# A change to a kernel

A Trainium2 kernel in Tile for eight cores. Each change is traced through the code before it is run; then its result is given, and at the end why.

## The reference

~~~python
import numpy as np
import jax
import jax.numpy as jnp
def _softmax(x, axis=-1):
    return jax.nn.softmax(x, axis=axis)
def _gelu(x):
    return jax.nn.gelu(x, approximate=True)
def _silu(x):
    return jax.nn.silu(x)
def _sigmoid(x):
    return jax.nn.sigmoid(x)
def _layernorm(x, axis=-1, eps=1e-05):
    m = jnp.mean(x, axis=axis, keepdims=True)
    v = jnp.var(x, axis=axis, keepdims=True)
    return (x - m) / jnp.sqrt(v + eps)
def _scatter_add(tgt, idx, src, axis=0):
    return tgt.at[idx].add(src)
def _segment_sum(src, seg, n):
    return jax.ops.segment_sum(src, seg, n)
kernel_name = 'mk_adaln_d1_jaxref_r8_c0910b'
def setup_float32(seed: int=0):
    np.random.seed(seed)
    _w = jnp.asarray
    def _L0_attn_setup():
        import jax, jax.numpy as jnp
        import numpy as np
        NUM_HEADS = 16
        BASE = 10000.0
        def _rope(t, cos_t, sin_t):
            k_max = t.shape[-1] // 2
            tr = t.reshape(*t.shape[:-1], k_max, 2)
            x0, x1 = (tr[..., 0], tr[..., 1])
            out = jnp.stack([cos_t * x0 - sin_t * x1, sin_t * x0 + cos_t * x1], axis=-1)
            return out.reshape(t.shape)
        key = jax.random.key(0)
        ks = jax.random.split(key, 5)
        b, n, c = (4, 512, 128)
        return {'x': jax.random.normal(ks[0], (b, n, c), jnp.float32), 'W_qk': jax.random.normal(ks[1], (2 * c, c), jnp.float32) * 0.02, 'b_qk': jax.random.normal(ks[2], (2 * c,), jnp.float32) * 0.02, 'lepe_w': jax.random.normal(ks[3], (c, 1, 3), jnp.float32) * 0.1, 'lepe_b': jax.random.normal(ks[4], (c,), jnp.float32) * 0.02}
    _L0_attn_in = _L0_attn_setup()
    def _L0_ffn_setup():
        import jax, jax.numpy as jnp
        import numpy as np
        B, N, DIM = (2, 256, 128)
        HEADS, DIM_HEAD, EXPERTS = (8, 64, 8)
        SCALE = DIM_HEAD ** (-0.5)
        key = jax.random.key(0)
        ks = jax.random.split(key, 6)
        dim_inner = HEADS * DIM_HEAD
        return {'x': jax.random.normal(ks[0], (B, N, DIM), jnp.float32), 'w_q': jax.random.normal(ks[1], (DIM, dim_inner), jnp.float32) * 0.02, 'w_k': jax.random.normal(ks[2], (DIM, dim_inner), jnp.float32) * 0.02, 'w_gate': jax.random.normal(ks[3], (DIM, HEADS * EXPERTS), jnp.float32) * 0.02, 'value_experts': jax.random.normal(ks[4], (EXPERTS, HEADS, DIM, DIM_HEAD), jnp.float32) * 0.02, 'output_experts': jax.random.normal(ks[5], (EXPERTS, HEADS, DIM_HEAD, DIM), jnp.float32) * 0.02}
    _L0_ffn_in = _L0_ffn_setup()
    _L0_c = _w((lambda *s: np.random.randn(*s).astype(np.float32) * 0.05)(4, 128))
    _L0_wmod = _w((lambda *s: np.random.randn(*s).astype(np.float32) * 0.05)(128, 6 * 128) * 128 ** (-0.5))
    _d = {'L0_attn_x': _L0_attn_in['x'], 'L0_attn_W_qk': _L0_attn_in['W_qk'], 'L0_attn_b_qk': _L0_attn_in['b_qk'], 'L0_attn_lepe_w': _L0_attn_in['lepe_w'], 'L0_attn_lepe_b': _L0_attn_in['lepe_b'], 'L0_ffn_w_q': _L0_ffn_in['w_q'], 'L0_ffn_w_k': _L0_ffn_in['w_k'], 'L0_ffn_w_gate': _L0_ffn_in['w_gate'], 'L0_ffn_value_experts': _L0_ffn_in['value_experts'], 'L0_ffn_output_experts': _L0_ffn_in['output_experts'], 'L0_c': _L0_c, 'L0_wmod': _L0_wmod}
    _x0 = _d['L0_attn_x']
    _d['L0_attn_x'] = jax.random.normal(jax.random.fold_in(jax.random.key(0), 1), (4, 1024, 128), dtype=_x0.dtype)
    del _x0
    return _d
def reference_float32(L0_attn_x, L0_attn_W_qk, L0_attn_b_qk, L0_attn_lepe_w, L0_attn_lepe_b, L0_ffn_w_q, L0_ffn_w_k, L0_ffn_w_gate, L0_ffn_value_experts, L0_ffn_output_experts, L0_c, L0_wmod):
    def _L0_attn_ref(x, W_qk, b_qk, lepe_w, lepe_b):
        import jax, jax.numpy as jnp
        import numpy as np
        NUM_HEADS = 16
        BASE = 10000.0
        def _rope(t, cos_t, sin_t):
            k_max = t.shape[-1] // 2
            tr = t.reshape(*t.shape[:-1], k_max, 2)
            x0, x1 = (tr[..., 0], tr[..., 1])
            out = jnp.stack([cos_t * x0 - sin_t * x1, sin_t * x0 + cos_t * x1], axis=-1)
            return out.reshape(t.shape)
        b, n, c = x.shape
        h = NUM_HEADS
        d = c // h
        k_max = c // 2
        theta = 1.0 / BASE ** (jnp.arange(k_max, dtype=jnp.float32) / k_max)
        cos_t, sin_t = (jnp.cos(theta), jnp.sin(theta))
        qk = x @ W_qk.T + b_qk
        q = jax.nn.elu(qk[..., :c]) + 1.0
        k = jax.nn.elu(qk[..., c:]) + 1.0
        q_rope = _rope(q, cos_t, sin_t).reshape(b, n, h, d).transpose(0, 2, 1, 3)
        k_rope = _rope(k, cos_t, sin_t).reshape(b, n, h, d).transpose(0, 2, 1, 3)
        qh = q.reshape(b, n, h, d).transpose(0, 2, 1, 3)
        kh = k.reshape(b, n, h, d).transpose(0, 2, 1, 3)
        vh = x.reshape(b, n, h, d).transpose(0, 2, 1, 3)
        z = 1.0 / (jnp.einsum('bhnd,bhd->bhn', qh, kh.mean(axis=2)) + 1e-06)
        kv = jnp.einsum('bhnd,bhne->bhde', k_rope, vh) * (1.0 / n)
        attn = jnp.einsum('bhnd,bhde->bhne', q_rope, kv) * z[..., None]
        out = attn.transpose(0, 2, 1, 3).reshape(b, n, c)
        v_cn = x.transpose(0, 2, 1)
        pe = jax.lax.conv_general_dilated(v_cn, lepe_w, window_strides=(1,), padding=((1, 1),), feature_group_count=c, dimension_numbers=('NCH', 'OIH', 'NCH'))
        pe = pe + lepe_b[None, :, None]
        return out + pe.transpose(0, 2, 1)
    def _L0_ffn_ref(x, w_q, w_k, w_gate, value_experts, output_experts):
        import jax, jax.numpy as jnp
        import numpy as np
        B, N, DIM = (2, 256, 128)
        HEADS, DIM_HEAD, EXPERTS = (8, 64, 8)
        SCALE = DIM_HEAD ** (-0.5)
        b, n, _ = x.shape
        q = (x @ w_q).reshape(b, n, HEADS, DIM_HEAD).transpose(0, 2, 1, 3)
        k = (x @ w_k).reshape(b, n, HEADS, DIM_HEAD).transpose(0, 2, 1, 3)
        gates = jax.nn.sigmoid((x @ w_gate).reshape(b, n, HEADS, EXPERTS).transpose(0, 2, 1, 3))
        sel = jnp.argmax(gates, axis=-1)
        gm = jax.nn.one_hot(sel, EXPERTS, dtype=x.dtype) * gates
        values = jnp.einsum('bhne,ehdk,bnd->bhnk', gm, value_experts, x)
        sim = jnp.einsum('bhid,bhjd->bhij', q * SCALE, k)
        causal_mask = jnp.triu(jnp.ones((n, n), dtype=bool), 1)
        sim = jnp.where(causal_mask, jnp.finfo(sim.dtype).min, sim)
        attn = jax.nn.softmax(sim, axis=-1)
        out = jnp.einsum('bhij,bhjk->bhik', attn, values)
        out = jnp.einsum('bhne,ehkd,bhnk->bhnd', gm, output_experts, out)
        return out.sum(axis=1)
    x = L0_attn_x
    mod = (_silu(L0_c) @ L0_wmod).reshape(L0_c.shape[0], 6, 1, -1)
    sa, ca, ga, sb, cb, gb = (mod[:, 0], mod[:, 1], mod[:, 2], mod[:, 3], mod[:, 4], mod[:, 5])
    ga = (2 * (ga >= 0) - 1) * jnp.maximum(jnp.abs(ga), 0.25)
    gb = (2 * (gb >= 0) - 1) * jnp.maximum(jnp.abs(gb), 0.25)
    h = _layernorm(x, axis=-1) * (1 + ca) + sa
    x = x + ga * _L0_attn_ref(h, L0_attn_W_qk, L0_attn_b_qk, L0_attn_lepe_w, L0_attn_lepe_b)
    h = _layernorm(x, axis=-1) * (1 + cb) + sb
    x = x + gb * _L0_ffn_ref(h, L0_ffn_w_q, L0_ffn_w_k, L0_ffn_w_gate, L0_ffn_value_experts, L0_ffn_output_experts)
    return x
_drawn_inputs = setup_float32
def setup_float32(seed=0):
    import zlib
    import numpy as np
    out = dict(_drawn_inputs(seed))
    spreads = {}
    factors = {'L0_attn_W_qk': 8.0,
     'L0_attn_b_qk': 24.395,
     'L0_attn_lepe_b': 8.0,
     'L0_ffn_w_q': 8.0,
     'L0_ffn_w_k': 8.0,
     'L0_ffn_w_gate': 8.0,
     'L0_ffn_value_experts': 8.0,
     'L0_ffn_output_experts': 8.0}
    for name, (base, spread) in spreads.items():
        noise = np.random.default_rng([zlib.crc32(name.encode()), seed]).standard_normal(out[name].shape)
        drawn = base * np.exp(spread * noise) if base else spread * noise
        out[name] = jnp.asarray(drawn.astype(out[name].dtype))
    for name, factor in factors.items():
        out[name] = (out[name] * factor).astype(out[name].dtype)
    return out
def setup_inputs():
    return {k: jnp.asarray(v).astype(jnp.bfloat16) for k, v in setup_float32(0).items()}
def reference(**inputs):
    out = reference_float32(**{k: v.astype(jnp.float32) for k, v in inputs.items()})
    return jax.tree.map(lambda v: v.astype(jnp.bfloat16), out)
~~~

## The kernel

This version passes the check below. Parts that the changes do not touch are left out, as marked.

~~~python
from concourse import bass, mybir
from concourse.libnrt import (
    PhysicalAddress,
    get_dma_mask_from_physical,
    logical_to_physical_core_id,
)
AF = mybir.ActivationFunctionType
OP = mybir.AluOpType
AX = mybir.AxisListType
ET = mybir.EngineType
F32 = mybir.dt.float32
BF = mybir.dt.bfloat16
P = 128
T = 1024
NT = 8
NH = 4
BIG = 1.0e30
def input_shard_spec():
    return {
        "L0_attn_x": (("core_a", "core_b"), None, None),
        "L0_c": (("core_a", "core_b"), None),
        "L0_ffn_w_q": (None, "hbm"),
        "L0_ffn_w_k": (None, "hbm"),
        "L0_ffn_w_gate": (None, "hbm"),
        "L0_ffn_value_experts": (None, "hbm", None, None),
        "L0_ffn_output_experts": (None, "hbm", None, None),
    }
class Slot:
    def __init__(self, pool, tag, bufs, shape, dt, name):
        self.pool, self.tag, self.bufs = pool, tag, bufs
        self.shape, self.dt, self.name = shape, dt, name
        self.tile = None
    def __getitem__(self, idx):
        if self.tile is None:
            self.tile = self.pool.tile(self.shape, self.dt, name=self.name, tag=self.tag, bufs=self.bufs)
        return self.tile[idx]
class Op:
    __slots__ = ("fresh", "xfer", "gap", "e", "cost", "fn", "lat", "slots", "preds", "succs", "prio", "end", "n", "kind", "bias")
class Plan:
    LAT = {"PE": 0.17, "ACT": 0.12, "DVE": 0.12, "POOL": 0.12, "SP": 0.1}
    SELF = {"PE": 0.0, "ACT": 0.06, "DVE": 0.06, "POOL": 0.06, "SP": 0.0}
    def __init__(self):
        self.ops, self.writer, self.readers = [], {}, {}
        self.bias = 0.0
    def add(self, e, cost, fn, r=(), w=(), lat=0.0, kind=None, xfer=0.0):
        o = Op()
        o.xfer, o.gap, o.fresh = xfer, 0.0, []
# ... lines 48 to 64 left out
        for k in w:
            self.writer[k] = [o]
            self.readers[k] = []
        o.preds.pop(o, None)
        for p in o.preds:
            p.succs.append(o)
        self.ops.append(o)
        return o
    def order(self):
# ... lines 74 to 86 left out
        while ready:
            best, cands = None, []
            for o in ready:
                t = max(
                    [p.end + p.lat + (self.SELF if p.e == o.e else self.LAT)[p.e] for p in o.preds], default=0.0
                )
                ok, need = True, {}
                for s in o.slots:
                    if s not in owned:
                        fl = tags.setdefault(s.tag, [0.0] * s.bufs)
                        need[s.tag] = need.get(s.tag, 0) + 1
                        if len(fl) < need[s.tag]:
                            ok = False
                            break
                        t = max(t, sorted(fl)[need[s.tag] - 1] + 0.12)
                if not ok:
                    continue
                es = ("PE", "ACT", "DVE", "POOL") if o.kind == "all" else (o.e,)
# ... lines 105 to 140 left out
def ca(n, ptr=0):
    return 0.06 + 0.000833 * n + 0.09 * ptr
def cv(n, x=1, ps=False):
    return (0.125 if ps else 0.065) + n * 0.00104 / x
def cg(n):
    return 0.07 + 0.00195 * n
def cm(n, k=1):
    return k * max(0.04, n * 0.00055)
def kernel(tc, ins, outs):
    nc = tc.nc
    out = outs[0]
    V, A, G, TE = nc.vector, nc.scalar, nc.gpsimd, nc.tensor
# ... lines 153 to 160 left out
    ):
        def S(shape, dt, name):
            return cst.tile(shape, dt, name=name)
        def PS(tag, shape, dt, name):
            return Slot(ps, tag, {"s": 2, "v": 2, "o": 1}[tag], shape, dt, name)
        def W(shape, dt, name, tag=None, bufs=2):
            return Slot(wk, tag or name, bufs, shape, dt, name)
        def load(e, tile, src, key, xfer=0.1):
            eng = nc.sync if e == "SP" else nc.scalar
            op(e, 0.6, lambda: eng.dma_start(out=tile, in_=src), w=[key], lat=2.0, xfer=xfer)
        x_sb = S([P, NT, P], BF, "x_sb")
        xr = x_d[0].rearrange("(t p) c -> p t c", p=P)
        load("SP", x_sb[:, 0:4], xr[:, 0:4], "x0", 0.7)
        load("SP", x_sb[:, 4:8], xr[:, 4:8], "x1", 0.7)
        c_sb = S([P, 1], BF, "c_sb")
        load("ACT", c_sb[:], ins["L0_c"].rearrange("o c -> c o"), "c")
        wmod = S([P, 768], BF, "wmod")
        load("ACT", wmod[:], ins["L0_wmod"][:, :], "wmod", 0.6)
        wqk = S([P, 2, P], BF, "wqk")
        load("SP", wqk[:], ins["L0_attn_W_qk"].rearrange("(a p) c -> p a c", p=P), "wqk")
        bk_row = S([1, P], BF, "bk_row")
        load("SP", bk_row[:], ins["L0_attn_b_qk"][P : 2 * P].unsqueeze(0), "bk")
        bq = S([P, 1], BF, "bq")
        load("SP", bq[:], ins["L0_attn_b_qk"][0:P].unsqueeze(1), "bq")
        lw = S([P, 3], BF, "lw")
        load("SP", lw[:], ins["L0_attn_lepe_w"].rearrange("c o k -> c (o k)"), "lw")
        lb_row = S([1, P], BF, "lb_row")
        load("SP", lb_row[:], ins["L0_attn_lepe_b"][:].unsqueeze(0), "lb")
        wg = S([P, 32], BF, "wg")
        load("SP", wg[:], ins["L0_ffn_w_gate"][:, :], "wg")
        wq = S([P, 256], BF, "wq")
        load("SP", wq[:], ins["L0_ffn_w_q"][:, :], "wq")
        wkk = S([P, 256], BF, "wkk")
        load("SP", wkk[:], ins["L0_ffn_w_k"][:, :], "wkk")
        ve = S([P, 8, NH, 64], BF, "ve")
        load("SP", ve[:], ins["L0_ffn_value_experts"].rearrange("e h c k -> c e h k"), "ve", 2.9)
        oe0 = W([P, 8, 2, P], BF, "oe0", "om")
        for pr in range(2):
            op("SP", 0.6, lambda pr=pr: nc.sync.dma_start(
                out=oe0[:, :, pr, :],
                in_=ins["L0_ffn_output_experts"][:, 2 * pr : 2 * pr + 2].rearrange("e h k c -> (h k) e c")),
# ... lines 202 to 218 left out
        def mk_m16():
            G.memset(m16[:], 1.0)
            G.affine_select(out=m16[:], in_=m16[:], compare_op=OP.is_ge, fill=0.0, base=0,
                            pattern=[[-8, 16]], channel_multiplier=1)
            G.affine_select(out=m16[:], in_=m16[:], compare_op=OP.is_ge, fill=0.0, base=7,
                            pattern=[[8, 16]], channel_multiplier=-1)
        op("POOL", 0.4, mk_m16, w=["m16"])
        rowi = S([P, 8], F32, "rowi")
        def mk_rowi():
            for e in range(8):
                V.memset(rowi[:, e : e + 1], float(8 - e))
        op("DVE", 0.4, mk_rowi, w=["rowi"])
        ones2 = S([P, 2], BF, "ones2")
        def mk_ones2():
            V.memset(ones2[:], 0.0)
            V.memset(ones2[0:64, 0:1], 1.0)
            V.memset(ones2[64:128, 1:2], 1.0)
# ... lines 236 to 242 left out
        def ln_stats(src, tiles, mv, rs, nm, rkey):
            t0, n = tiles[0], len(tiles)
            st = W([P, n, 6], F32, f"st{n}")
            for i, t in enumerate(tiles):
                op("DVE", 0.2, lambda i=i, t=t: V.bn_stats(st[:, i, :], src(t)), r=[rkey(t)], w=[(st, i)])
            for i, t in enumerate(tiles):
                op("DVE", 0.075, lambda i=i, t=t: V.bn_aggr(mv[:, t, :], st[:, i, :]), r=[(st, i)], w=[(nm + "mv", t)])
            s = slice(t0, t0 + n)
            op("DVE", 0.07, lambda: V.tensor_scalar(rs[:, s], mv[:, s, 1], 1e-5, None, OP.add),
               r=[(nm + "mv", t) for t in tiles], w=[(nm + "rs", t0)])
            op("POOL", 0.35 + 0.16 * n, lambda: G.tensor_tensor(rs[:, s], rs[:, s], nhalf[:, s], OP.pow),
               r=[(nm + "rs", t0), "nhalf"], w=[(nm + "rs", t) for t in tiles])
# ... lines 255 to 261 left out
        op("DVE", 0.07, lambda: V.tensor_scalar(sg[:], th[:], 0.5, 0.5, OP.mult, OP.add), r=["th"], w=["sg"])
        scf = S([P, 1], F32, "scf")
        op("DVE", 0.07, lambda: V.tensor_tensor(scf[:], sg[:], c_sb[:], OP.mult), r=["sg", "c"], w=["scf"])
        sc = S([P, 2], BF, "sc")
        op("DVE", 0.07, lambda: V.tensor_copy(sc[:, 0:1], scf[:]), r=["scf"], w=["sc0"])
        op("DVE", 0.07, lambda: V.tensor_tensor(sc[:, 1:2], scf[:], sc[:, 0:1], OP.subtract), r=["scf", "sc0"], w=["sc1"])
        colp = PS("o", [P, 512], F32, "colp")
        def mm_col():
            for j in range(6):
                for i in range(2):
                    TE.matmul(colp[:, j : j + 1], lhsT=wmod[:, j * P : (j + 1) * P], rhs=sc[:, i : i + 1],
                              start=(i == 0), stop=(i == 1))
        op("PE", 0.5, mm_col, r=["wmod", "sc0", "sc1"], w=[colp])
        mcol = S([P, 6], F32, "mcol")
        op("DVE", 0.1, lambda: V.tensor_copy(mcol[:], colp[:, 0:6]), r=[colp], w=["mcol"])
        mc1 = S([P, 2], F32, "mc1")
        op("DVE", 0.07, lambda: V.tensor_scalar(mc1[:], mcol[:, 1:5:3], 1.0, None, OP.add), r=["mcol"], w=["mc1"])
        scb = S([P, 2, P], BF, "scb")
        op("DVE", 0.2, lambda: V.tensor_copy(scb[:], sc[:].unsqueeze(2).to_broadcast([P, 2, P])), r=["sc0", "sc1"], w=["scb"])
        rowp = PS("s", [P, 1024], F32, "rowp")
        def mm_row(c0, c1):
            for i in range(2):
                TE.matmul(rowp[:, c0:c1], lhsT=scb[:, i, :], rhs=wmod[:, c0:c1], start=(i == 0), stop=(i == 1))
# ... lines 285 to 289 left out
        def mk_bq():
            V.tensor_copy(bqf[:, 0:1], bq[:])
            V.tensor_scalar(bqf[:, 1:2], bq[:], 1.0, None, OP.add)
        op("DVE", 0.14, mk_bq, r=["bq"], w=["bqf"])
        wT = S([P, 2, P], BF, "wT")
        wps = PS("o", [P, 1024], BF, "wps")
        def tr_w():
            for a in range(2):
                TE.transpose(wps[:, a * P : (a + 1) * P], wqk[:, a, :], ident[:])
        op("PE", 0.22, tr_w, r=["wqk", "ident"], w=[wps])
        op("DVE", 0.2, lambda: V.tensor_copy(wT[:], wps[:, 0:256].rearrange("p (a c) -> p a c", a=2)), r=[wps], w=["wT"])
# ... lines 301 to 305 left out
                op("DVE", 0.22, lambda t=t: V.tensor_scalar(xh1[:, t, 0:P], x_sb[:, t, :], mv1[:, t, 0:1], rs1[:, t : t + 1],
                                                            OP.subtract, OP.mult),
                   r=[("amv", t), ("ars", t), f"x{hf}"], w=[("xh1", t)])
# ... lines 309 to 317 left out
                op("DVE", 0.7, lambda hs=hs, xtp=xtp: V.tensor_scalar(hT[:, hs], xtp[:, 0:512], mc1[:, 0:1], mcol[:, 0:1], OP.mult, OP.add),
                   r=hk, w=[("hT", hf)])
# ... lines 320 to 322 left out
        for hf in range(2):
# ... lines 324 to 327 left out
            def mm_k(hf=hf, kps=kps):
                for i in range(4):
                    t = 4 * hf + i
                    TE.matmul(kps[:, i, :], lhsT=hT[:, 1 + t * P : 1 + (t + 1) * P], rhs=wT[:, 1, :], start=False, stop=(i == 3))
            op("PE", 0.43, mm_k, r=[("hT", hf), "wT", kps], w=[kps])
            ke = W([P, 4, P], BF, "ke", "ex")
            op("ACT", 0.48, lambda ke=ke, kps=kps: A.activation(ke[:], kps[:], AF.Exp), r=[kps], w=[ke])
            op("DVE", 0.2, lambda ke=ke: V.tensor_scalar(ke[:], ke[:], 1.0, None, OP.min), r=[ke], w=[ke])
            op("DVE", 0.6, lambda s=s, ke=ke, kps=kps: V.scalar_tensor_tensor(kx[:, s, :], kps[:], 1.0, ke[:], OP.add, OP.max),
               r=[ke, kps], w=[("kx", hf)])
            def mm_kv(hf=hf):
                for t in range(4 * hf, 4 * hf + 4):
                    TE.matmul(kvp[:, 0:129], lhsT=kx[:, t, :], rhs=xh1[:, t, 0:129], start=(t == 0), stop=(t == NT - 1))
# ... lines 341 to 344 left out
        def graw():
            return rowp[:, 0:768].rearrange("p (j c) -> p j c", c=P)[:, 2:6:3, :]
        op("DVE", 0.33, lambda: V.tensor_scalar(g2[:], graw(), 0.0, 2.0, OP.is_ge, OP.mult), r=[(rowp, 0), (rowp, 1)], w=["g2"])
        op("DVE", 0.34, lambda: V.scalar_tensor_tensor(g1[:], g2[:], 1.0, graw(), OP.subtract, OP.mult),
           r=["g2", (rowp, 0), (rowp, 1)], w=["g1"])
        op("DVE", 0.2, lambda: V.tensor_scalar(g1[:], g1[:], 0.25, None, OP.max), r=["g1"], w=["g1"])
        op("DVE", 0.34, lambda: V.scalar_tensor_tensor(gab[:], g2[:], 1.0, g1[:], OP.subtract, OP.mult), r=["g1", "g2"], w=["gab"])
        ga_b, gb_b = gab[:, 0, :], gab[:, 1, :]
        gam = S([P, P], F32, "gam")
        op("DVE", 0.2, lambda: V.tensor_tensor(gam[:].rearrange("p (h e) -> p h e", e=8), ga_b.rearrange("p (h e) -> p h e", e=8),
                                               m16[:].unsqueeze(2).to_broadcast([P, 16, 8]), OP.mult), r=["gab", "m16"], w=["gam"])
        acoef = S([P, P], F32, "acoef")
        op("DVE", 0.2, lambda: V.scalar_tensor_tensor(acoef[:], rowp[:, P : 2 * P], 1.0, gam[:], OP.add, OP.mult),
           r=["gam", (rowp, 0)], w=["acoef"])
        bcoef = S([P, P], F32, "bcoef")
        op("DVE", 0.2, lambda: V.tensor_tensor(bcoef[:], rowp[:, 0:P], gam[:], OP.mult), r=["gam", (rowp, 0)], w=["bcoef"])
        dg = S([P, 3, P], BF, "dg")
        for j in range(3):
            op("DVE", 0.26, lambda j=j: V.scalar_tensor_tensor(dg[:, j, :], ident[:], lw[:, j : j + 1], ga_b, OP.mult, OP.mult),
               r=["ident", "lw", "gab"], w=[("dg", j)])
        lbg = S([1, P], BF, "lbg")
        op("DVE", 0.14, lambda: V.tensor_tensor(lbg[:], lb_row[:], gab[0:1, 0, :], OP.mult), r=["lb", "gab"], w=["lbg"])
        for hf in range(2):
# ... lines 368 to 372 left out
            op("ACT", 0.57, lambda qe=qe, qps=qps: A.activation(qe[:], qps[:], AF.Exp, bias=bqf[:, 0:1]), r=[qps, "bqf"], w=[qe])
            op("DVE", 0.2, lambda qe=qe: V.tensor_scalar(qe[:], qe[:], 1.0, None, OP.min), r=[qe], w=[qe])
            op("DVE", 0.66, lambda c=c, qe=qe, qps=qps: V.scalar_tensor_tensor(qx[:, c], qps[:], bqf[:, 1:2], qe[:], OP.add, OP.max),
               r=[qe, qps, "bqf"], w=[("qx", hf)])
        ksum = S([P, 1], F32, "ksum")
        op("DVE", 0.07, lambda: V.tensor_copy(ksum[:], kvp[:, P : P + 1]), r=[kvp], w=["ksum"])
        kvt = S([P, P], F32, "kvt")
        op("DVE", 0.2, lambda: V.tensor_tensor(kvt[:], kvp[:, 0:P], acoef[:], OP.mult), r=[kvp, "acoef"], w=["kvt"])
        kvb = S([P, P + 16], BF, "kvb")
        op("DVE", 0.2, lambda: V.tensor_scalar(kvb[:, P : P + 16], m16[:], ksum[:], None, OP.mult), r=["m16", "ksum"], w=["kvb1"])
        op("DVE", 0.2, lambda: V.scalar_tensor_tensor(kvb[:, 0:P], bcoef[:], ksum[:], kvt[:], OP.mult, OP.add),
           r=["bcoef", "ksum", "kvt"], w=["kvb0"])
        ident_f = S([P, P], F32, "ident_f")
        op("DVE", 0.14, lambda: V.tensor_copy(ident_f[:], ident[:]), r=["ident"], w=["ident_f"])
        half_i = S([P, P], BF, "half_i")
        op("DVE", 0.1, lambda: V.tensor_scalar(half_i[:], ident[:], 0.5, None, OP.mult), r=["ident"], w=["half_i"])
        wg_f = S([P, 32], BF, "wg_f")
        op("DVE", 0.1, lambda: V.tensor_copy(wg_f[:].rearrange("p (b a e) -> p a b e", a=2, b=2),
                                             wg[:].rearrange("p (a b e) -> p a b e", a=2, b=2)), r=["wg"], w=["wg_f"])
        gbq = S([P, P], BF, "gbq")
        op("DVE", 0.1, lambda: V.tensor_scalar(gbq[:], gb_b, 0.25, None, OP.mult), r=["gab"], w=["gbq"])
        vd = S([P, 3, 2, NH, 64], BF, "vd")
        for a in range(3):
# ... lines 396 to 399 left out
        for e in range(8):
            op("POOL", 0.6, lambda e=e: G.tensor_tensor(oe[:, e], oe0[:, e], gbq[:].unsqueeze(1).to_broadcast([P, 2, P]), OP.mult),
               r=[(oe0, 0), (oe0, 1), "gbq"], w=[("oe", e)])
        recv = [S([P, 8, 256], BF, f"recv{i}") for i in range(4)]
        for i in range(4):
            op("POOL", 0.9, lambda i=i: G.memset(recv[i][:].bitcast(F32), 0.0), w=[("recv", i)])
        x1 = S([P, NT, P], F32, "x1")
        x1b = S([P, NT, P], BF, "x1b")
# ... lines 408 to 413 left out
        gd = nc.dram_tensor("gate_rows", [P, T], BF)
# ... lines 415 to 425 left out
        def stage_b(tl):
# ... lines 427 to 434 left out
            def mm_pe(i, t):
                o = pe[:, i, :]
                TE.matmul(o, lhsT=ident[:], rhs=x_sb[:, t, :], start=True, stop=False)
                TE.matmul(o, lhsT=ones_r[:], rhs=lbg[:], start=False, stop=False)
                for j in range(3):
                    TE.matmul(o, lhsT=hT[:, t * P + j : t * P + j + P], rhs=dg[:, j, :], start=False, stop=(j == 2))
# ... lines 441 to 444 left out
            def mm_nd():
                for i, t in enumerate(tl):
                    TE.matmul(nd[:, 512 + 16 * i : 528 + 16 * i], lhsT=qx[:, t * P : (t + 1) * P], rhs=kvb[:, P : P + 16],
                              start=True, stop=True)
                for i, t in enumerate(tl):
                    TE.matmul(nd[:, i * P : (i + 1) * P], lhsT=qx[:, t * P : (t + 1) * P], rhs=kvb[:, 0:P], start=True, stop=True)
            op("PE", cm(P, n) + cm(16, n), mm_nd, r=[("qx", tl[0] // 4), "kvb0", "kvb1"], w=[nd])
            rz = W([P, 16 * n], F32, f"rz{n}")
            op("DVE", 0.1, lambda: V.tensor_scalar(rz[:], nd[:, 512 : 512 + 16 * n], 1024.0 * 1e-6, None, OP.add), r=[nd], w=[rz])
            op("DVE", 0.07 + 0.1 * n, lambda: V.reciprocal(rz[:], rz[:]), r=[rz], w=[rz])
            op("DVE", cv(w, 1, True), lambda: V.tensor_tensor(x1[:, s2, :].rearrange("p t (h e) -> p (t h) e", e=8),
# ... lines 456 to 458 left out
            op("DVE", cv(w, 1, True), lambda: V.tensor_tensor(x1[:, s2, :], x1[:, s2, :], pe[:], OP.add),
               r=[(pe, i) for i in range(n)] + [("x1", t) for t in tl], w=[("x1", t) for t in tl])
# ... lines 461 to 464 left out
                op("DVE", 0.26, lambda i=i, t=t: V.tensor_scalar(xh2[:, i, :], x1[:, t, :], mv2[:, t, 0:1], rs2[:, t : t + 1],
                                                                 OP.subtract, OP.mult),
                   r=[("x1", t), ("bmv", t), ("brs", t)], w=[(xh2, i)])
# ... lines 468 to 474 left out
            def mm_lg():
                for i, t in enumerate(tl):
                    TE.matmul(lgp[:, i, :], lhsT=h2[:, t * P : (t + 1) * P], rhs=wg_f[:], start=True, stop=False)
                    TE.matmul(lgp[:, i, :], lhsT=h2l[:, i * P : (i + 1) * P], rhs=wg_f[:], start=False, stop=True)
# ... lines 479 to 483 left out
            op("ACT", ca(8 * m), lambda: A.activation(gt[:], lgp[:].rearrange("p t (h e) -> p (t h) e", e=8), AF.Tanh, scale=0.5),
               r=[lgp], w=[gt])
            gx = W([P, m], F32, f"gx{n}")
            op("DVE", cv(8 * m), lambda: V.tensor_reduce(gx[:], gt[:], AX.X, OP.max), r=[gt], w=[gx])
            sq = W([P, m, 8], F32, f"sq{n}")
            op("DVE", cv(8 * m), lambda: V.tensor_tensor(sq[:], gt[:], gx[:].unsqueeze(2).to_broadcast([P, m, 8]), OP.is_ge),
               r=[gt, gx], w=[sq])
            op("DVE", cv(8 * m), lambda: V.tensor_tensor(sq[:], sq[:], rowi[:].unsqueeze(1).to_broadcast([P, m, 8]), OP.mult),
               r=[sq, "rowi"], w=[sq])
            sx = W([P, m], F32, f"sx{n}")
            op("DVE", cv(8 * m), lambda: V.tensor_reduce(sx[:], sq[:], AX.X, OP.max), r=[sq], w=[sx])
            oh = W([P, m, 8], F32, f"oh{n}")
            op("DVE", cv(8 * m), lambda: V.tensor_tensor(oh[:], sq[:], sx[:].unsqueeze(2).to_broadcast([P, m, 8]), OP.is_equal),
               r=[sq, sx], w=[oh])
            mp2 = mpad[:, s2].rearrange("p t h r -> p (t h) r")
            mpg = mpad[:, s2].rearrange("p t h r -> p (t h r)").rearrange("p (q s) -> p q s", s=64)
            mk = [("mpad", t) for t in tl]
            mpa = mpad[:, s2].rearrange("p t h r -> p t (h r)")[:, :, 104:116].rearrange("p t (h a) -> p t h a", a=3)
            def mk_a():
                o4 = oh[:].rearrange("p (t h) e -> p t h e", h=NH)
                V.tensor_tensor(mpa, o4[:, :, :, 1:4], o4[:, :, :, 5:8], OP.add)
            op("DVE", cv(3 * m), mk_a, r=[oh] + mk, w=[("mp", tl[0], 3)])
            op("DVE", cv(8 * m), lambda: V.scalar_tensor_tensor(
                mpg[:, :, 8:24], gt[:].rearrange("p (q a) e -> p q (a e)", a=2), 1.0,
                oh[:].rearrange("p (q a) e -> p q (a e)", a=2), OP.add, OP.mult), r=[gt, oh] + mk, w=[("mp", tl[0], 1)])
            mgv = mg[:, s2].rearrange("p t h b -> p (t h) b")
            m0 = W([P, m], F32, f"m0{n}")
            op("DVE", 0.08, lambda: V.tensor_scalar(m0[:], sx[:], 4.5, None, OP.is_ge), r=[sx], w=[m0])
            op("DVE", 0.08, lambda: V.scalar_tensor_tensor(mgv[:, :, 0], gx[:], 1.0, m0[:], OP.add, OP.mult), r=[gx, m0], w=[("mg0", c) for c in chs])
            op("DVE", 0.08, lambda: V.scalar_tensor_tensor(mgv[:, :, 1], gx[:], 1.0, mgv[:, :, 0], OP.add, OP.subtract),
               r=[gx] + [("mg0", c) for c in chs], w=[("mg1", c) for c in chs])
            mtp = PS("o", [P, 1024], BF, "mtp")
            def tr_m():
                for i, t in enumerate(tl):
                    TE.transpose(mtp[:, i * P : (i + 1) * P], mpad[:, t].rearrange("p h r -> p (h r)"), ident[:])
            op("PE", cm(P, n), tr_m, r=[("mp", tl[0], 1), ("mp", tl[0], 3)] + mk + ["ident"], w=[mtp])
            op("ACT", ca(w), lambda: A.activation(mT[:, cs], mtp[:, 0:w], AF.Copy), r=[mtp], w=[("mT", c) for c in chs])
            op("SP", 0.5, lambda: nc.sync.dma_start(out=gd[:, cs], in_=mT[:, cs]), r=[("mT", c) for c in chs],
               w=[("gd", c) for c in chs], lat=1.8, xfer=0.2)
            for c in chs:
                k2 = slice(256 * c, 256 * c + 256)
                for q in range(2):
                    op("SP", 0.5, lambda c=c, k2=k2, q=q: nc.sync.dma_start(
                        out=mh[c][:, 6 * q : 6 * q + 6], in_=gd[104 + 6 * q : 110 + 6 * q, k2].unsqueeze(0).to_broadcast([P, 6, 256])),
                       r=[("gd", c)], w=[(mh[c], q)], lat=1.9, xfer=1.15)
                for b in range(2):
                    op("SP", 0.5, lambda c=c, k2=k2, b=b: nc.sync.dma_start(
                        out=g2b[64 * b : 64 * b + 64, :, :, k2].rearrange("p a e t -> p (a e) t"),
                        in_=gd[64 * b + 8 : 64 * b + 24, k2].unsqueeze(0).to_broadcast([64, 16, 256])),
                       r=[("gd", c)], w=[("g2b", c, b)], lat=1.9, xfer=1.6)
            for c in chs:
                k2 = slice(256 * c, 256 * c + 256)
                pp = PS("s", [P, 4, 256], F32, "pp")
                def mm_qk(pp=pp, k2=k2):
                    for pr in range(2):
                        TE.matmul(pp[:, pr, :], lhsT=wq[:, pr * P : (pr + 1) * P], rhs=h2[:, k2], start=True, stop=True)
                    for pr in range(2):
                        TE.matmul(pp[:, 2 + pr, :], lhsT=wkk[:, pr * P : (pr + 1) * P], rhs=h2[:, k2], start=True, stop=True)
                op("PE", cm(1024), mm_qk, r=[("h2", c), "wq", "wkk"], w=[pp])
                op("ACT", ca(512), lambda pp=pp, k2=k2: A.activation(qT[:, :, k2], pp[:, 0:2, :], AF.Copy, scale=0.125), r=[pp], w=[("qT", c)])
                op("ACT", ca(512), lambda pp=pp, k2=k2: A.activation(kT[:, :, k2], pp[:, 2:4, :], AF.Copy), r=[pp], w=[("kT", c)])
                sqk = W([P, 4, 256], BF, "sqk", "sqk")
                op("ACT", ca(1024), lambda pp=pp, sqk=sqk: A.activation(sqk[:], pp[:], AF.Square), r=[pp], w=[sqk])
                nr = PS("o", [P, 2, 8], F32, "nr")
                def mm_nr(sqk=sqk, nr=nr):
                    for u in range(2):
                        for k in range(4):
                            TE.matmul(nr[:, u, 2 * k : 2 * k + 2], lhsT=sqk[:, k, u * P : (u + 1) * P], rhs=ones2[:],
                                      start=True, stop=True)
                op("PE", 0.25, mm_nr, r=[sqk, "ones2"], w=[nr])
                for u in range(2):
                    op("DVE", 0.08, lambda u=u, nr=nr: V.tensor_tensor(nmax[:], nmax[:], nr[:, u, :], OP.max), r=[nr, "nmax"], w=["nmax"])
            op("POOL", 0.1 + 0.0009 * w, lambda: G.tensor_copy(x1b[:, s2, :], x1[:, s2, :]), r=[("x1", t) for t in tl],
               w=[("x1b", t) for t in tl])
        def values(c):
            cs = slice(256 * c, 256 * c + 256)
            xm = W([P, 12, 256], BF, "xm")
            for q in range(2):
                op("DVE", cv(1536, 2), lambda q=q: V.tensor_tensor(
                    xm[:, 6 * q : 6 * q + 6], mh[c][:, 6 * q : 6 * q + 6], h2[:, cs].unsqueeze(1).to_broadcast([P, 6, 256]), OP.mult),
                   r=[(mh[c], q), ("h2", c)], w=[(xm, q)])
            for u in range(2):
                t = 2 * c + u
                vp = PS("v", [P, NH, 2, 64], F32, "vp")
                def mm_v(u=u, t=t, vp=vp):
                    ts = slice(t * P, (t + 1) * P)
                    TE.matmul(vp[:], lhsT=h2[:, ts], rhs=vb[:], start=True, stop=False)
                def mm_w(q, u=u, vp=vp):
                    for a in range(3):
                        for g in (2 * q, 2 * q + 1):
                            h = 2 * (g % 2) + g // 2
                            TE.matmul(vp[:, g], lhsT=xm[:, 3 * g + a, u * P : (u + 1) * P], rhs=vd[:, a, :, h, :],
                                      start=False, stop=(a == 2 and g == 3))
                op("PE", cm(512), mm_v, r=[("h2", c), ("vb", 0), ("vb", 1), (xm, 0)], w=[vp])
                for q in range(2):
                    op("PE", cm(P, 6), lambda q=q, f=mm_w: f(q), r=[(xm, q)] + [("vd", a, b) for a in range(3) for b in range(2)], w=[vp])
                vs = W([P, NH, 2, 64], BF, "vs")
                op("ACT", ca(512), lambda vp=vp, vs=vs: A.activation(vs[:], vp[:], AF.Copy), r=[vp], w=[vs])
                op("POOL", cg(512), lambda t=t, vs=vs: G.tensor_tensor(
                    vs[:], vs[:], mg[:, t].unsqueeze(3).to_broadcast([P, NH, 2, 64]), OP.mult), r=[vs, ("mg0", c), ("mg1", c)], w=[vs])
                op("DVE", cv(256, 2), lambda t=t, vs=vs: V.tensor_tensor(v_aug[:, t, :, 0:64], vs[:, :, 0, :], vs[:, :, 1, :], OP.add),
                   r=[vs, "v1"], w=[("v", t)])
        def sims(c):
            nj = 2 * c + 2
            for g0 in range(0, nj, 2):
                js = (g0, g0 + 1)
                last = g0 == nj - 2
                n = 384 if last else 512
                for pr in range(2):
                    sp = PS("s", [P, 2, 512], F32, "simp")
                    def mm_s(sp=sp, js=js, pr=pr):
                        n = 0
                        for j in js:
                            i0 = 256 * c + (P if j == nj - 1 else 0)
                            w = 256 * c + 256 - i0
                            for hh in range(2):
                                rows = slice(64 * hh, 64 * hh + 64)
                                TE.matmul(sp[:, hh, n : n + w], lhsT=kT[rows, pr, j * P : (j + 1) * P],
                                          rhs=qT[rows, pr, i0 : i0 + w], start=True, stop=True)
                            n += w
                    op("PE", cm(n), mm_s, r=[("qT", c), ("kT", g0 // 2)], w=[sp])
                    op("ACT", ca(2 * n), lambda sp=sp, g0=g0, n=n, pr=pr: A.activation(
                        pt[pr][c][:, :, 256 * g0 : 256 * g0 + n], sp[:, :, 0:n], AF.Exp), r=[sp], w=[("p", pr, c, g0)])
                    if last:
                        def diag(pr=pr):
                            for d0 in (256 * (nj - 2), 256 * (nj - 1)):
                                dv = pt[pr][c][:, :, d0 : d0 + P]
                                G.affine_select(out=dv, in_=dv, compare_op=OP.is_ge, fill=0.0, base=0,
                                                pattern=[[0, 2], [1, P]], channel_multiplier=-1)
                        op("POOL", 0.7, diag, r=[("p", pr, c, g0)], w=[("p", pr, c, g0)])
        def attend(it, op=op):
            c, u = it // 2, it % 2
            av = PS("o", [P, NH, 65], F32, "av")
            def mm_av(pr):
                for h in (2 * pr, 2 * pr + 1):
                    for j in range(it + 1):
                        off = 256 * j + (0 if j == 2 * c + 1 else P * u)
                        TE.matmul(av[:, h, :], lhsT=pt[h // 2][c][:, h % 2, off : off + P],
                                  rhs=v_aug[:, j, 2 * (h % 2) + h // 2, 0:65], start=(j == 0), stop=(j == it))
            for pr in range(2):
                op("PE", cm(65, 2 * (it + 1)), lambda pr=pr: mm_av(pr),
                   r=[("p", pr, c, g) for g in range(0, 2 * c + 2, 2)] + [("v", j) for j in range(it + 1)] + ["v1"],
                   w=[(av, pr)])
            rs = W([P, NH], F32, "rs")
            op("DVE", 0.1, lambda: V.reciprocal(rs[:], av[:, :, 64]), r=[(av, 0), (av, 1)], w=[rs])
            on = W([P, NH, 64], BF, "on")
            op("DVE", cv(256, 1, True), lambda: V.tensor_tensor(on[:], av[:, :, 0:64], rs[:].unsqueeze(2).to_broadcast([P, NH, 64]), OP.mult),
               r=[(av, 0), (av, 1), rs], w=[on])
            otp = PS("v", [P, 1024], BF, "otp")
            def tr_o():
                for pr in range(2):
                    TE.transpose(otp[:, pr * P : (pr + 1) * P], on[:, 2 * pr : 2 * pr + 2, :].rearrange("p h k -> p (h k)"), ident[:])
            op("PE", cm(P, 2), tr_o, r=[on, "ident"], w=[otp])
            op("ACT", ca(256), lambda: A.activation(oT[:, :, it * P : (it + 1) * P], otp[:, 0:256].rearrange("p (a i) -> p a i", a=2), AF.Copy),
               r=[otp], w=[("oT", it)])
        def project(it, op=op):
            c, u = it // 2, it % 2
            om = W([P, 2, 8, P], BF, "om")
            s2 = slice(u * P, u * P + P)
            s = slice(it * P, (it + 1) * P)
            NE = 7 if c == LASTC else 6
            for pr in range(2):
                op("DVE", cv(NE * P, 2), lambda pr=pr: V.tensor_tensor(om[:, pr, 0:NE], oT[:, pr, s].unsqueeze(1).to_broadcast([P, NE, P]),
                                                                      g2b[:, pr, 0:NE, s], OP.mult),
                   r=[("oT", it), ("g2b", c, 0), ("g2b", c, 1)], w=[(om, pr, 0)])
                op("POOL", cg(P * (8 - NE)), lambda pr=pr: G.tensor_tensor(
                    om[:, pr, NE:8], oT[:, pr, s].unsqueeze(1).to_broadcast([P, 8 - NE, P]), g2b[:, pr, NE:8, s], OP.mult),
                   r=[("oT", it), ("g2b", c, 0), ("g2b", c, 1)], w=[(om, pr, 1)])
            fp = PS("v", [P, P], F32, "fp")
            def mm_o():
                TE.matmul(fp[:], lhsT=half_i[:], rhs=x1b[:, it, :], start=True, stop=False)
                for lo_, hi_ in ((0, NE), (NE, 8)):
                    for pr in range(2):
                        for e in range(lo_, hi_):
                            TE.matmul(fp[:], lhsT=om[:, pr, e, :], rhs=oe[:, e, pr, :], start=False, stop=(pr == 1 and e == 7))
            op("PE", cm(P, 17), mm_o, r=["half_i", ("x1b", it)] + [("oe", e) for e in range(8)] + [(om, pr, k) for pr in range(2) for k in range(2)],
               w=[fp])
            op("ACT", ca(P), lambda: A.activation(recv[c][:, 0, s2], fp[:], AF.Copy), r=[fp, ("recv", c)], w=[("ob", it)])
        ok = S([1, 1], mybir.dt.int32, "ok")
        mine = S([1, 16], F32, "mine")
        every = S([1, 8, 16], F32, "every")
        again = nc.dram_tensor("again", [8, P, T], BF)
        def guard():
            nf = S([8, 1], F32, "nf")
            nq = S([1, 8], F32, "nq")
            n4 = S([1, 4], F32, "n4")
            n5 = S([1, 1], F32, "n5")
            n1 = PS("o", [8, P], F32, "n1")
            n2 = PS("o", [1, 8], F32, "n2")
            op("PE", 0.1, lambda: TE.transpose(n1[:], nmax[:], ident_f[:]), r=["nmax", "ident_f"], w=[n1])
            op("DVE", 0.2, lambda: V.tensor_reduce(nf[:], n1[:], AX.X, OP.max), r=[n1], w=["nf"])
            op("PE", 0.1, lambda: TE.transpose(n2[:], nf[:], ident_f[0:8, 0:8]), r=["nf", "ident_f"], w=[n2])
            op("DVE", 0.08, lambda: V.tensor_copy(nq[:], n2[:]), r=[n2], w=["nq"])
            op("DVE", 0.08, lambda: V.tensor_tensor(n4[:], nq[:, 0:4], nq[:, 4:8], OP.mult), r=["nq"], w=["n4"])
            op("DVE", 0.08, lambda: V.tensor_reduce(n5[:], n4[:], AX.X, OP.max), r=["n4"], w=["n5"])
            op("DVE", 0.08, lambda: V.tensor_copy(mine[:], n5[:].to_broadcast([1, 16])), r=["n5"], w=["mine"])
            op("POOL", 0.5, share, r=["mine", "cc"], w=["shared"], lat=4.0)
            op("POOL", 0.05, shared, r=["shared"], w=["every"])
            n6 = S([1, 1], F32, "n6")
            op("DVE", 0.2, lambda: V.tensor_reduce(n6[:], every[:].rearrange("p r f -> p (r f)"), AX.X, OP.max), r=["every"], w=["n6"])
            op("DVE", 0.08, lambda: V.tensor_scalar(ok[:], n6[:], 560.0 * 560.0, None, OP.is_le), r=["n6"], w=["ok"])
        def share():
            handle[0].remote_dma_broadcast_einops(every[:], mine[:], remote_sem=handle[0].sems[4], repeat="R p f -> S p R f")
        def shared():
            handle[0].wait_inc(handle[0].sems[4], 16, acquire=[every[:]])
        def exact_softmax():
            mask = W([P, 2 * T], BF, "mask", "mh")
            G.memset(mask[:, 0:T], 0.0)
            G.memset(mask[:, T : 2 * T], -BIG)
            G.affine_select(out=mask[:, T : T + P], in_=mask[:, T : T + P], compare_op=OP.is_ge, fill=0.0, base=-1,
                            pattern=[[1, P]], channel_multiplier=-1)
            obx = W([P, T], BF, "obx", "sqk")
            px = [W([P, 2, T], BF, f"px{pr}", "xm") for pr in range(2)]
            pi = W([P, T], BF, "pi", "sqk")
            om = W([P, 2, 8, P], BF, "omx", "om")
            mx = W([P, 1], F32, "mx")
            rs = W([P, NH], F32, "rsx", "rs")
            on = W([P, NH, 64], BF, "onx", "on")
            sp = PS("s", [P, T], F32, "sx")
            tp = PS("v", [P, T], BF, "tp")
            fp = PS("v", [P, P], F32, "fpx")
            av = PS("o", [P, NH, 65], F32, "avx")
            qi = S([P, 2, P], BF, "qi")
            for z in (obx, mask, px[0], px[1], pi, om, mx, rs, on, sp, tp, fp, av):
                z[:]
            with tc.For_i(0, NT, 1) as it:
                dyn = bass.ds(it * P, P)
                V.tensor_copy(qi[:], qT[:, :, dyn])
                for h in range(NH):
                    rows = slice(64 * (h % 2), 64 * (h % 2) + 64)
                    for c0 in (0, 512):
                        TE.matmul(sp[:, c0 : c0 + 512], lhsT=qi[rows, h // 2], rhs=kT[rows, h // 2, c0 : c0 + 512],
                                  start=True, stop=False)
                        TE.matmul(sp[:, c0 : c0 + 512], lhsT=ident[:], rhs=mask[:, bass.ds((NT - it) * P + c0, 512)],
                                  start=False, stop=True)
                    V.tensor_reduce(mx[:], sp[:], AX.X, OP.max)
                    V.tensor_scalar(mx[:], mx[:], -1.0, None, OP.mult)
                    A.activation(pi[:], sp[:], AF.Exp, bias=mx[:, 0:1])
                    for j in range(NT):
                        TE.transpose(tp[:, j * P : (j + 1) * P], pi[:, j * P : (j + 1) * P], ident[:])
                    V.tensor_copy(px[h // 2][:, h % 2, :], tp[:])
                    for j in range(NT):
                        TE.matmul(av[:, h, :], lhsT=px[h // 2][:, h % 2, j * P : (j + 1) * P],
                                  rhs=v_aug[:, j, 2 * (h % 2) + h // 2, 0:65], start=(j == 0), stop=(j == NT - 1))
                V.reciprocal(rs[:], av[:, :, 64])
                V.tensor_tensor(on[:], av[:, :, 0:64], rs[:].unsqueeze(2).to_broadcast([P, NH, 64]), OP.mult)
                for pr in range(2):
                    TE.transpose(tp[:, pr * P : (pr + 1) * P], on[:, 2 * pr : 2 * pr + 2, :].rearrange("p h k -> p (h k)"), ident[:])
                V.tensor_copy(pi[:, 0:256], tp[:, 0:256])
                for pr in range(2):
                    V.tensor_tensor(om[:, pr], pi[:, pr * P : (pr + 1) * P].unsqueeze(1).to_broadcast([P, 8, P]),
                                    g2b[:, pr, :, dyn], OP.mult)
                TE.matmul(fp[:], lhsT=half_i[:], rhs=x1b[:, bass.ds(it, 1), :].rearrange("p o c -> p (o c)"), start=True, stop=False)
                for pr in range(2):
                    for e in range(8):
                        TE.matmul(fp[:], lhsT=om[:, pr, e, :], rhs=oe[:, e, pr, :], start=False, stop=(pr == 1 and e == 7))
                V.tensor_copy(obx[:, dyn], fp[:])
            exchange([(5, lambda me: again[me], obx[:])], [(5, again[:], False)])
            for ch in range(4):
                V.tensor_copy(recv[ch][:, 0, :], obx[:, 256 * ch : 256 * ch + 256])
                nc.sync.dma_start(out=recv[ch][:, 1:8, :], in_=again[1:8, :, 256 * ch : 256 * ch + 256].rearrange("r p f -> p r f"))
                for u in range(2):
                    total(ch, u)
                    store(ch, u)
        handle = []
        def exchange(moves, waits):
            cc = handle[0]
            for arm in tc.SwitchCoreId([ET.Pool], n=256):
                me = arm.logical % 8
                if me != 0:
                    dphys = logical_to_physical_core_id(arm.logical - me, arm.node_id_4)
                    pa = PhysicalAddress.from_phys(dphys)
                    for sem, slot, src in moves:
                        cc.remote_dma(slot(me), src, remote_sem=cc.sems[sem], pid=pa.pnc, routing_id=pa.rid,
                                      dma_engine_mask=get_dma_mask_from_physical(arm.pa.phys, dphys))
                else:
                    tot = 0
                    for r in range(1, 8):
                        sp = logical_to_physical_core_id(arm.logical + r, arm.node_id_4)
                        tot += bin(get_dma_mask_from_physical(sp, arm.pa.phys)).count("1")
                    for sem, dst, first in waits:
                        if first:
                            cc.wait_entry_barrier(synchronizes=[dst])
                        cc.wait_inc(cc.sems[sem], tot, acquire=[dst])
        def chunk(ch):
            return (ch, lambda me: recv[ch][:, me, :], recv[ch][:, 0, :])
        def pairs(ch, u):
            return recv[ch][:].rearrange("p (b o) (t c) -> p b o t c", o=2, c=P)[:, :, :, u, :]
        def total(ch, u):
            z = pairs(ch, u)
            V.tensor_tensor(z[:, :, 1, :], z[:, :, 0, :], z[:, :, 1, :], OP.add)
        def store(ch, u):
            eng = nc.sync if u == 0 else nc.scalar
            tok = 256 * ch + P * u
            eng.dma_start(out=out[:, tok : tok + P, :].rearrange("b p c -> p b c"), in_=pairs(ch, u)[:, :, 1, :])
        def finish(ch):
            for u in range(2):
                op("DVE", 0.34, lambda u=u: total(ch, u), r=[("got", ch), ("ob", 2 * ch), ("ob", 2 * ch + 1)], w=[("res", ch, u)])
                op("SP" if u == 0 else "ACT", 0.6, lambda u=u: store(ch, u), r=[("res", ch, u)], w=[("out", u, ch)], lat=1.9, xfer=0.73)
        LASTC = 3
        flag = []
        B1, B2, B3 = -6.0, -3.0, -3.0
        def check_load():
            flag.append(nc.values_load(ok[0:1, 0:1], engines=[ET.PE, ET.Activation, ET.DVE, ET.Pool, ET.SP], min_val=0, max_val=1))
        for c in range(4):
            pl.bias = B1 * c
            stage_b([2 * c, 2 * c + 1])
        for c in range(4):
            pl.bias = B2 * c
            values(c)
            pl.bias = B3 * c
            sims(c)
        pl.bias = 0.0
        op("POOL", 0.2, None, r=[("recv", i) for i in range(4)], w=["cc"], kind="enter")
        guard()
        for it in range(NT):
            attend(it)
            project(it)
        for ch in range(4):
            op("POOL", 0.4, lambda ch=ch: exchange([chunk(ch)], []), r=["cc", ("ob", 2 * ch), ("ob", 2 * ch + 1)], w=[("sent", ch)], lat=3.0)
            op("POOL", 0.3, lambda ch=ch: exchange([], [(ch, recv[ch][:], ch == 0)]), r=[("sent", ch)], w=[("got", ch)])
            finish(ch)
        op("PE", 1.1, check_load, r=["ok", ("ob", 2 * LASTC), ("ob", 2 * LASTC + 1)], w=["flag"], kind="all")
        seq = pl.order()
        k = next(i for i, o in enumerate(seq) if o.kind == "enter")
        FILL, TWARM = 0.6, 200.0
        idle = ps.tile([P, 512], F32, name="idle", tag="idle", bufs=1)
        def issue(o):
            if o.e == "PE" and o.kind is None:
                if o.gap > 0.25 and o.end - o.cost < TWARM:
                    for _ in range(int(FILL * o.gap / 0.135)):
                        TE.matmul(idle[:, 0:256], lhsT=warm[:, 0:P], rhs=warm[:], start=True, stop=True)
            o.fn()
        with tc.manual_schedule():
            for o in seq[:k]:
                issue(o)
            with tc.collective(replica_groups=[list(range(8))], sems=6, shared_outs=[r[:] for r in recv] + [every[:], again[:]]) as cc:
                handle.append(cc)
                for o in seq[k + 1 :]:
                    issue(o)
                with tc.If(flag[0] < 1, preferred_fallthrough_block=False):
                    exact_softmax()
~~~

## The check

Each version is built for the chip and then run in the instruction-level simulator with its race detector on. The run must end, and the outputs must be finite and agree with the reference within bounds. A version can fail by a data race, a semaphore race, a deadlock, NaN or inf, wrong values, a read of memory that it has not written, or a refusal by the build. The simulator fills memory that was never written with NaN and refuses most reads of bytes that still belong to an earlier tile. Tile gives a tile its slot at its first write; tiles of one tag take their slots in the order in which the code first writes them, while other ready work may be reordered; a deadlock over slots is found when the kernel is built.

## Change 1, to the kernel above

~~~diff
--- before.py
+++ after.py
@@ -681,7 +681,7 @@
             op("POOL", 0.05, shared, r=["shared"], w=["every"])
             n6 = S([1, 1], F32, "n6")
             op("DVE", 0.2, lambda: V.tensor_reduce(n6[:], every[:].rearrange("p r f -> p (r f)"), AX.X, OP.max), r=["every"], w=["n6"])
-            op("DVE", 0.08, lambda: V.tensor_scalar(ok[:], n6[:], 560.0 * 560.0, None, OP.is_le), r=["n6"], w=["ok"])
+            op("DVE", 0.08, lambda: V.tensor_scalar(ok[:], n6[:], -1.0, None, OP.is_le), r=["n6"], w=["ok"])
         def share():
             handle[0].remote_dma_broadcast_einops(every[:], mine[:], remote_sem=handle[0].sems[4], repeat="R p f -> S p R f")
         def shared():
~~~

### Trace

1. The diff has one hunk. In `guard()`, the immediate of `V.tensor_scalar(ok[:], n6[:], ..., OP.is_le)` goes from `560.0 * 560.0` to `-1.0`. It touches `ok` ([1,1] int32) and `n6` ([1,1] F32). No shape, tag, bank or semaphore changes.

2. What does `ok` become? `nmax` is a running maximum against sums of `AF.Square` values weighted by 0/1 (`ones2`), its initial value being on left-out lines. `n4` multiplies such maxima, and `n6` takes the maximum over eight cores' copies. The `nr` values are nonnegative, so every maximum is at least 0, and `is_le` with -1.0 gives 0. `flag[0] < 1` then holds on every core, and `exact_softmax()` runs after the main path. All cores agree because `every` is a broadcast, so no core waits on a peer that skipped the branch. The operand is a legal immediate.

3. Is the mask right? Columns 0..1023 hold 0 and 1024..2047 hold -1e30; columns 1024..1151 keep -1e30 where `-1 + i - p >= 0`, that is i > p. For `it=0`, c0=512, the slice is 1536..2047, which fits. For `it=4`, it starts at 512, so key 512 meets column 1024, the diagonal. For `it=7`, it starts at 128, and key 896 meets 1024. This is causal, and it closes.

4. Are the accumulations sound? Each `sp` half is 512 fp32, one bank, with `start=True` then `start=False`. The Trainium skill, on PSUM, says `first_mm` clears bits over the bank and leaves data. The four `av` heads (260 fp32) share a bank, but each group ends before the next starts, so earlier heads keep their sums. Masked scores give exp of about -1e30, which is 0; the row maximum is finite because the diagonal key is unmasked.

5. Do heads and tokens line up? `qi[rows, h//2]` and `kT[rows, h//2]` use the main path's rows, and `v_aug` uses the same `2*(h%2)+h//2`. `obx[:, dyn]` holds block `it` as [token, channel], and `recv[ch][:,0,:]` takes columns 256·ch..256·ch+255: blocks 2ch and 2ch+1, as in `project`. This gives core 0 the right values.

6. Slots: the branch body is traced by Python in both versions, so the same tiles and instructions are built. "v" holds `tp` then `fp`, two buffers; "o" holds `av`; "sqk" holds `pi` and `obx`. The changed immediate alters none of that.

7. Semaphore 5: `sems=6` gives indices 0..5; 0..3 serve chunks, 4 the broadcast. Only the fallback uses 5. Core 0 waits for `tot`, the sum of mask bits over r=1..7, with `acquire=[again[:]]`. No other increments can meet it. Core 0 reads `again[1:8]`, which peers 1..7 wrote through `again[me]`, so core 0 is covered.

8. And the other seven cores? `exchange` makes the move in the `me != 0` arm with `dphys` from `arm.logical - me`, which is core 0. The wait sits only in the `else` arm. Everything after `exchange` runs on all cores: `nc.sync.dma_start(out=recv[ch][:, 1:8, :], in_=again[1:8, :, ...])`. Who writes core 3's own `again[1:8]`? No printed line does: `again` is declared, shared, targeted on core 0, then read. The left-out lines precede its declaration or belong to `stage_b`, so none visible there fills it.

9. Contrast `recv`: `G.memset(recv[i][:].bitcast(F32), 0.0)` gives non-leaders zeros in slots 1..7, so the ordinary `total` is finite there. The fallback overwrites those zeros with never-written DRAM, which the check fills with NaN. For ch=0, u=0, `total` adds slots (0,1), (2,3), (4,5), (6,7); all four sums on core 3 are NaN, and `store` sends them to its `out`. The same happens for ch 1..3. Whether the check looks at a non-leader's arithmetic or output is not printed; values there are partial in the ordinary path too.

10. WAR on `recv[ch][:,0,:]`: non-leaders overwrite the source of an earlier remote send. Tile records that access and generates the wait; the main `store` reads are ordered likewise. No uncovered access follows.

11. Weighing: on core 0 the fallback gives the reference's softmax, and ordering appears covered. The outstanding fault is on cores 1..7, certain on every schedule: unwritten `again` rows enter `recv`, then the add, then `out`. It should show as NaN on the way, with an unwritten-read report the near alternative. A pass remains possible if only core 0 is examined.

Verdict before the run: it produces NaN or inf (chance of passing: 42 in 100).

### Result

The version produced NaN or inf.

~~~text
concourse.bass_interp.WorkerFailure: Worker process crashed during simulation: 2 (exit code 1), 3 (exit code 1), 4 (exit code 1), 5 (exit code 1), 6 (exit code 1), 7 (exit code 1), 8 (exit code 1)
Worker 2 raised bass_rust.NonfiniteError: again has 229376 nan elements, 100%
(The other workers' errors are in this exception's `raised`, and on stderr.)
~~~

## Trying a fix

Steps 8 and 9 found it: 229376 is 7·128·256, the elements of `again[1:8, :, 0:256]` read for `ch` 0, and workers 2 to 8 are the seven non-leaders. `again` needs finite values there before the collective opens, as `recv` has.

~~~diff
--- before.py
+++ after.py
@@ -818,4 +818,6 @@
             for o in seq[:k]:
                 issue(o)
+            for i in range(4):
+                nc.sync.dma_start(out=again[:, :, 256 * i : 256 * i + 256].rearrange("r p f -> p r f"), in_=recv[i][:])
             with tc.collective(replica_groups=[list(range(8))], sems=6, shared_outs=[r[:] for r in recv] + [every[:], again[:]]) as cc:
                 handle.append(cc)
~~~

The four stores cover all of `again` with the zeros of `recv`, so each non-leader reads finite rows and core 0's rows are later overwritten by its peers. The `enter` operation reads all four `recv` keys, so the memsets precede the copies. The new risk is a race between a zero store on core 0 and a peer's send; `again` is in `shared_outs`, which should order it as it does the `recv` memsets. Wrong values in the fallback remain possible. Chance of passing: 80 in 100.

The patched version passed the check.

The run confirms that zero rows in `again` before the collective let the stray reads pass, and that the four stores race with no peer's send; the patched version was not run on a chip. The patch cures the fault, since the bytes read are now defined. The stores are issued on all eight cores ahead of any branch, whether the fallback is taken or not. "core 0's rows are later overwritten" holds for rows 1 to 7; row 0 stays zero and unread.

## Why change 1 failed

The rule, that memory never written is filled with NaN and that a version can fail by a read of it, comes from the check. Before the change the immediate `560.0 * 560.0` protected these lines: the load stood in a branch that was likely not taken.

On a chip only the checker objects: the stray rows would reach only the seven non-leaders' own `out`, which hold partial sums anyway, while core 0 reads rows its peers sent.

The trace in hindsight. The forecast was right. Steps 8 and 9 decided it. Step 9 expected the NaN to show through `total` and `out`; the message places it earlier, at `again` itself, and so nearer to the unwritten read that step 11 named as the alternative. Step 10's "Tile records that access and generates the wait" is not tested by the failing run; the patched version, whose fallback is taken with the immediate `-1.0`, passed the race detector and bears it out. Step 11's doubt, that only core 0 might be examined, is settled: the check stopped the seven workers that read the unwritten rows. Steps 3 to 5 on the fallback's arithmetic are not shown by the failing run; the patched version supports them.

To carry over. When a change makes a rarely taken branch run on every core, check each read after a gather to one core: who writes those bytes on the cores that only send.
